# A change to a kernel

A Trainium2 kernel in raw Bass. Each change is traced through the code before it is run; then its result is given, and at the end why.

## The inputs

The reference program's inputs, by name, type and shape:

~~~text
L0_attn_x: float32 [16, 512, 128]
L0_attn_gate_w: float32 [8, 128]
L0_attn_q_w: float32 [128, 128]
L0_attn_k_w: float32 [8, 128, 128]
L0_attn_v_w: float32 [8, 128, 128]
L0_attn_fmq1_w: float32 [16, 16]
L0_attn_fmq2_w: float32 [16, 16]
L0_attn_fmk1_w: float32 [16, 16]
L0_attn_fmk2_w: float32 [16, 16]
L0_attn_norm_w: float32 [16]
L0_attn_o_w: float32 [128, 128]
L0_ffn_lin0_w: float32 [128, 128]
L0_ffn_lin0_b: float32 [128]
L0_ffn_swi1_w1: float32 [128, 128]
L0_ffn_swi1_b1: float32 [128]
L0_ffn_swi1_w2: float32 [128, 128]
L0_ffn_swi1_b2: float32 [128]
L0_ffn_gate_w: float32 [8, 128]
L0_ffn_exp_w1: float32 [8, 128, 128]
L0_ffn_exp_w3: float32 [8, 128, 128]
L0_ffn_exp_w2: float32 [8, 128, 128]
L0_ffn_sh_w1: float32 [128, 256]
L0_ffn_sh_w3: float32 [128, 256]
L0_ffn_sh_w2: float32 [256, 128]
L0_ffn_lin1_w: float32 [128, 128]
L0_ffn_lin1_b: float32 [128]
L0_ffn_swi2_w1: float32 [128, 128]
L0_ffn_swi2_b1: float32 [128]
L0_ffn_swi2_w2: float32 [128, 128]
L0_ffn_swi2_b2: float32 [128]
L0_c: float32 [16, 128]
L0_wmod: float32 [128, 768]
~~~

## The kernel

This version passes the check below. Parts that the changes do not touch are left out, as marked.

~~~python
from contextlib import ExitStack
import concourse.bass as bass
from concourse import mybir
ALU = mybir.AluOpType
ACT = mybir.ActivationFunctionType
AX = mybir.AxisListType
F32 = mybir.dt.float32
F32R = mybir.dt.float32r
BF16 = mybir.dt.bfloat16
U32 = mybir.dt.uint32
I32 = mybir.dt.int32
P = 128
D = 128
NB = 16
S = 512
NT = S // P
TILES = NB * NT
E = 8
TOPA = 2
TOPF = 4
CAP = 256
H = 8
DK = 16
C = 64
NCH = CAP // C
ROW = 2 * D
G = NB * E
# ... lines 28 to 34 left out
def past(eng, semaphore, value):
    if not isinstance(value, int) or value > 0:
        eng.wait_ge(semaphore, value)
def adaln_block(nc, x, gate_wT, q_w, k_w, v_wT, fmT, norm_c, o_wT, lin0, lin0_b, s1w1, s1b1, s1w2, s1b2, fgateT,
                ew1, ew3, ew2, shw1, shw3, shw2, lin1, lin1_b, s2w1, s2b1, s2w2, s2b2, cT, wmod, out):
    ctx = ExitStack()
    with ctx:
# ... lines 42 to 45 left out
        hs = nc.dram_tensor("routed_rows", [G * CAP, ROW], F32, kind="Internal").ap()
        halves = hs.rearrange("r (k d) -> (r k) d", k=2)
        bank = [ctx.enter_context(nc.psum_tensor(f"bank{i}", [P, 512], F32)) for i in range(8)]
        x_all = sb("x_all", [P, TILES, D])
        hq = sb("hq", [P, TILES, ROW])
# ... lines 51 to 71 left out
        wslot = sb("wslot", [P, TILES, TOPA])
        idxs = sb("idxs", [P, TILES, TOPA], U32)
        idxg = sb("idxg", [P, TILES, TOPA], U32)
# ... lines 75 to 104 left out
        EARLY = 2
# ... lines 106 to 110 left out
        s_z = [sem("first_rows_zeroed"), sem("other_rows_zeroed")]
# ... lines 112 to 157 left out
        with nc.Block() as block:
            @block.sync
            def _(sp):
# ... lines 161 to 169 left out
                zr = CAP * E * ROW // (P * ZW)
                def zero_rows(b):
                    sp.dma_start(hs[b * CAP * E:(b + 1) * CAP * E, :].rearrange("(p r) w -> p (r w)", p=P)
                                 .rearrange("p (r w) -> p r w", w=ZW),
                                 zero[:, :, :].to_broadcast([P, zr, ZW])).then_inc(s_z[b >= EARLY], 16)
                sp.wait_ge(s_zero, 1)
                for b in range(EARLY):
# ... lines 177 to 189 left out
                for b in range(EARLY, NB):
# ... lines 191 to 200 left out
            def _(pool):
# ... lines 202 to 232 left out
                link(pool.iota(erow[:, :, :], [[E * CAP, NB], [CAP, E]], base=CAP, channel_multiplier=0,
# ... lines 234 to 236 left out
            def _(act):
# ... lines 238 to 249 left out
                def step(i, u, at):
                    if at < NB:
                        act.wait_ge(s_xT, i + 1)
                        act.activation(hT[:, u, :], bank[0][:, :], ACT.Identity, bias=mods[:, 0, bass.ds(i, 1)],
                                       scale=mods[:, 1, bass.ds(i, 1)]).then_inc(s_hT, 1)
                    if at:
                        act.wait_ge(s_hb, i)
                        act.activation(hq[:, bass.ds((i - 1) * NT, NT), 0:D],
                                       bank[6][:, :].rearrange("p (i d) -> p i d", d=D), ACT.Copy).then_inc(s_hqh, 1)
                    if at < NB:
                        act.wait_ge(s_qp, i + 1)
                        past(act, s_qf, i - 1)
                        act.activation(q1s[:, u, :], bank[2 + 2 * u][:, :], ACT.Copy).then_inc(s_q1, 1)
                    if at:
                        act.wait_ge(s_qb, i)
                        act.activation(hq[:, bass.ds((i - 1) * NT, NT), D:ROW],
# ... lines 266 to 270 left out
            def _(pe):
# ... lines 272 to 289 left out
                def step(i, u, at):
                    if at < NB:
                        pe.wait_ge(s_xh, i + 1)
                        past(pe, s_hT, i)
# ... lines 294 to 296 left out
                    if at:
                        past(pe, s_lg, i - 1)
# ... lines 299 to 302 left out
                        past(pe, s_hqh, i - 1)
# ... lines 304 to 307 left out
                    if at < NB:
                        pe.wait_ge(s_hT, i + 1)
                        past(pe, s_qf, i - 1)
# ... lines 311 to 313 left out
                    if at:
                        pe.wait_ge(s_qf, i)
                        past(pe, s_hqq, i - 1)
# ... lines 317 to 327 left out
            def _(dve):
# ... lines 329 to 365 left out
                def normalise(b, u):
                    past(dve, s_xT, b - 1)
                    for k in range(NT):
                        t = b * NT + k
                        ins = dve.tensor_scalar(xh[:, u, k, :], x_all[:, t, :], mean[:, bass.ds(t, 1)],
                                                rstd[:, bass.ds(t, 1)], ALU.subtract, ALU.mult)
                    ins.then_inc(s_xh, 1)
                def step(i, u, at):
                    if at < NB - 1:
                        normalise(i + 1, 1 - u)
                    if at:
                        dve.wait_ge(s_lgp, i)
                        dve.tensor_copy(lg[:, bass.ds((i - 1) * NT, NT), :],
                                        bank[1][:, 0:NT * E].rearrange("p (i e) -> p i e", e=E)).then_inc(s_lg, 1)
                    if at < NB:
                        dve.wait_ge(s_q1, i + 1)
                        past(dve, s_qb, i - 1)
# ... lines 383 to 420 left out
                link(dve.tensor_scalar(keep, cnt, float(CAP), None, ALU.is_le))
                for i in range(NT):
                    link(dve.tensor_tensor(cb[:, :, i, :], erow[:, :, :], cb[:, :, i, :], ALU.subtract))
                for s, oh in enumerate((one, two)):
# ... lines 425 to 435 left out
                    link(dve.tensor_copy(idxs[:, :, s], row))
# ... lines 437 to 442 left out
        srow = tb("srow", [P, NT, ROW])
        sidx = tb("sidx", [P, NT * TOPA], U32)
# ... lines 445 to 449 left out
        vx = tb("vx", [P, 2, NCH, 4, 2, DK])
        att = tb("att", [P, NCH, 4, C])
        qx = tb("qx", [P, 2, NCH, 4, C])
        oTs = tb("oTs", [P, 2 * P])
        st = tb("st", [P, 3, P])
        ob = tb("ob", [P, 2, 2, P])
        s_scat = sem("rows_scattered")
        s_ld = [sem(f"rows_loaded{i}") for i in range(RING)]
        s_t = sem("rows_turned")
        s_te = sem("turned_copied")
        s_qa = sem("q_split_upper")
        s_qd = sem("q_split_lower")
        s_k = sem("k_products")
        s_ke = sem("k1_copied")
        s_kf = sem("k_features")
        s_kt = sem("k_turned")
        s_kte = sem("k_rows_copied")
        s_v = sem("values_ready")
        s_ve = sem("values_copied")
        s_vz = sem("zeros_between")
        s_s = sem("scores_ready")
        s_a = sem("scores_masked")
        s_st = sem("states_ready")
        s_stm = sem("states_masked")
        s_ste = sem("states_summed")
        s_o = sem("attended")
        s_oc = sem("attended_copied")
        s_ot = sem("attended_turned")
        s_oe = sem("attended_rows_ready")
        s_os = [sem("attended_stored0"), sem("attended_stored1")]
        gst = tb("gst", [P, NT * TOPA, D])
        gidx = tb("gidx", [P, NT * TOPA], U32)
        sqs = tb("sqs", [P, NT, D])
        ss = tb("ss", [P, NT * H])
        rr = tb("rr", [P, NT * H])
        rt = tb("rt", [P, NT * H])
        on = tb("on", [P, NT, D])
        jt = tb("jt", [P, S])
        jm = tb("jm", [P, S])
        js = tb("js", [P, S])
        h2 = tb("h2", [P, S])
        bst = tb("bst", [P, NT, 6])
        mv = tb("mv", [P, NT, 2])
        v4 = tb("v4", [P, NT])
        r4 = tb("r4", [P, NT])
        t4 = tb("t4", [P, NT])
        s_g = sem("rows_gathered")
        s_gm = sem("gathered_weighed")
        s_cc = sem("combine_chain")
        s_on = sem("heads_normalised")
        s_onT = sem("heads_turned")
        s_onc = sem("heads_copied")
        s_y = sem("projected")
        s_yc = sem("gated")
        s_yT = sem("gated_turned")
        s_x2 = sem("residual_added")
        s_nc = sem("norm_chain")
        s_fx = sem("ff_normalised")
        s_fT = sem("ff_turned")
        s_fh = sem("ff_modulated")
        s_l0 = sem("ff_linear")
        s_l0c = sem("ff_linear_copied")
        s_w1 = sem("ff_gate_product")
        s_sg = sem("ff_gate")
        s_w2 = sem("ff_up_product")
        s_h2 = sem("ff_hidden")
        s_rl = sem("router_products")
        s_rlc = sem("router_copied")
        s_hk = sem("ff_hidden_kept")
        h_all = hq[:, :, D:ROW]
        LAG = 3
        def rounds(eng, batch, end):
            for b in range(LAG):
                batch(b, b)
            with eng.Fori(LAG, NB - 2) as b:
                batch(b, LAG)
            for b in range(NB - 2, end):
                batch(b, b)
        def there(at):
            return 0 <= at < NB
# ... lines 530 to 541 stand in the diff
                    pool.drain()
# ... lines 543 to 553 stand in the diff
                    past(pool, s_gm, b)
                    pool.tensor_copy(gidx[:, :], idxg[:, bass.ds(b * NT, NT), :].rearrange("p i s -> p (i s)"))
                    pool.drain()
                    for k in range(NT * TOPA):
                        pool.indirect_dma_start(gst[:, k, :], None, halves,
                                                bass.IndirectOffsetOnAxis(gidx[:, k:k + 1], 0),
                                                bounds_check=2 * G * CAP - 1, oob_is_err=False).then_inc(s_g, 16)
                def batch(b, at):
                    if there(at - 3):
                        pool.wait_ge(s_h2, b - 2)
                        pool.tensor_copy(h_all[:, bass.ds((b - 3) * NT, NT), :],
                                         h2[:, :].rearrange("p (i d) -> p i d", d=D)).then_inc(s_hk, 1)
                    if there(at - 1):
# ... lines 567 to 574 stand in the diff
            def _(sp):
                hv = hs.rearrange("(g a p) w -> g p a w", a=2, p=P)
                ov = hs[:, 0:D].rearrange("(g a p) d -> g p a d", a=2, p=P)
                def load(g, slot):
                    sp.dma_start(rows[:, slot, :, :], hv[g]).then_inc(s_ld[slot], 16)
                def batch(b, at):
                    last = at == NB - 1
                    for e in range(E):
                        g = b * E + e
                        if not last or e < E - AHEAD - RING:
                            sp.wait_ge(s_t, g + AHEAD + 1)
                            if e == E - AHEAD - RING:
                                sp.wait_ge(s_scat, 16 * NT * TOPA * (b + 2))
                            load(g + AHEAD + RING, (e + AHEAD) % RING)
                        sp.wait_ge(s_oe, g + 1)
                        sp.dma_start(ov[g], ob[:, e % 2, :, :]).then_inc(s_os[e % 2], 16)
                sp.wait_ge(s_scat, 16 * NT * TOPA)
                for e in range(RING):
                    load(e, e)
                for e in range(AHEAD):
                    sp.wait_ge(s_t, e + 1)
                    load(RING + e, e)
                rounds(sp, batch, NB)
                for i in range(2):
                    sp.wait_ge(s_os[i], 16 * G // 2)
            @block.scalar
            def _(act):
                def turn(n, e):
                    act.wait_ge(s_t, n + 1)
                    act.activation(turned[:, e % RING, :, :].rearrange("p a c -> p (a c)"), bank[2][:, :],
                                   ACT.Copy).then_inc(s_te, 1)
                def split_q(n, e):
                    for p in (0, 1):
                        r = slice(32 * p, 32 * p + 32)
                        ins = act.activation(qx[r, e % 2, :, p, :],
                                             turned[r, e % RING, 1, :].rearrange("r (n t) -> r n t", t=C), ACT.Copy)
                    ins.then_inc(s_qa, 1)
                def first_k(n):
                    act.wait_ge(s_k, n + 1)
                    past(act, s_kf, n)
                    act.activation(k1s[:, :], bank[5][:, 0:2 * P], ACT.Copy).then_inc(s_ke, 1)
                def keep_values(n, e):
                    act.wait_ge(s_v, n + 1)
                    for par in range(2):
                        r = slice(par * C, (par + 1) * C)
                        ins = act.activation(vx[r, e % 2, :, :, par, :],
                                             bank[6][r, 0:NCH * C].rearrange("r (n p d) -> r n p d", n=NCH, d=DK),
                                             ACT.Copy)
                    ins.then_inc(s_ve, 1)
                def keep_k(n):
                    act.wait_ge(s_kt, n + 1)
                    act.activation(kr[:, :, :].rearrange("p n c -> p (n c)"), bank[4][:, 0:3 * P],
                                   ACT.Copy).then_inc(s_kte, 1)
                def keep_outputs(g):
                    act.wait_ge(s_o, g + 1)
                    act.activation(oTs[:, :], bank[7][:, 0:2 * P], ACT.Copy).then_inc(s_oc, 1)
                def output_rows(g, b, e):
                    act.wait_ge(s_ot, g + 1)
                    past(act, s_os[e % 2], 16 * (b * (E // 2) + e // 2))
                    act.activation(ob[:, e % 2, :, :].rearrange("p a c -> p (a c)"), bank[4][:, 0:2 * P],
                                   ACT.Copy).then_inc(s_oe, 1)
                def step(b, e):
                    if e == 0:
                        act.wait_ge(s_onT, b + 1)
                        act.activation(jt[:, :], bank[3][:, :], ACT.Copy).then_inc(s_onc, 1)
                    elif e == 1:
                        act.wait_ge(s_y, b + 1)
                        act.activation(jm[:, :], bank[3][:, :], ACT.Copy,
                                       scale=mods[:, 2, bass.ds(b, 1)]).then_inc(s_yc, 1)
                    elif e == 4:
                        act.wait_ge(s_fT, b + 1)
                        act.activation(jt[:, :], bank[3][:, :], ACT.Identity, bias=mods[:, 3, bass.ds(b, 1)],
                                       scale=mods[:, 4, bass.ds(b, 1)]).then_inc(s_fh, 1)
                    elif e == 5:
                        act.wait_ge(s_l0, b + 1)
                        act.activation(jm[:, :], bank[3][:, :], ACT.Identity, bias=bias[:, 0:1]).then_inc(s_l0c, 1)
                    elif e == 6:
                        act.wait_ge(s_w1, b + 1)
                        act.activation(js[:, :], bank[3][:, :], ACT.Silu, bias=bias[:, 1:2]).then_inc(s_sg, 1)
                def batch(b, at):
# ... lines 655 to 679 left out
                act.wait_ge(s_vz, 1)
# ... lines 681 to 686 left out
            def _(pe):
# ... lines 688 to 706 left out
                def turn_k(n):
                    pe.wait_ge(s_kf, n + 1)
                    past(pe, s_oe, n - 1)
# ... lines 710 to 713 left out
                def scores(g, e):
# ... lines 715 to 717 left out
                    for n in range(NCH):
                        mm = pe.matmul(bank[n // 2][:, n % 2 * 4 * C:(n % 2 + 1) * 4 * C],
                                       kx[:, n, :, :].rearrange("p r t -> p (r t)"),
                                       qx[:, e % 2, n, :, :].rearrange("p h t -> p (h t)"), start=True, stop=True)
                        if n % 2:
                            mm.then_inc(s_s, 1)
                def states(g, e):
                    pe.wait_ge(s_kte, g + 1)
                    pe.wait_ge(s_ve, g + 1)
                    past(pe, s_oc, g)
                    for m in range(NCH - 1):
                        mm = pe.matmul(bank[7][:, m * P:(m + 1) * P], kr[:, m, :],
                                       vx[:, e % 2, m, :, :, :].rearrange("p h r d -> p (h r d)"),
                                       start=True, stop=True)
                    mm.then_inc(s_st, 1)
                def attend(g, e):
# ... lines 734 to 739 left out
                    for n in range(NCH):
                        for p in range(4):
                            mm = pe.matmul(bank[7][32 * p:32 * p + 32, n * C:(n + 1) * C],
                                           vx[:, e % 2, n, p, :, :].rearrange("p r d -> p (r d)"),
# ... lines 744 to 756 left out
                def step(b, at, e):
                    if e == 0 and there(at):
                        pe.wait_ge(s_on, b + 1)
                        past(pe, s_h2, b)
# ... lines 761 to 775 left out
                    elif e == 4 and there(at):
                        pe.wait_ge(s_fx, b + 1)
                        past(pe, s_rlc, b)
# ... lines 779 to 817 left out
            def _(dve):
# ... lines 819 to 826 left out
                def split_q(n, e):
                    dve.wait_ge(s_te, n + 1)
                    for p in (2, 3):
                        r = slice(32 * p, 32 * p + 32)
                        ins = dve.tensor_copy(qx[r, e % 2, :, p, :],
# ... lines 832 to 856 left out
                def combine(b, e):
                    def link(ins):
                        combined[0] += 1
                        ins.then_inc(s_cc, 1)
                        dve.wait_ge(s_cc, COMBINE * b + combined[0])
                    gv = gst[:, :, :].rearrange("p (i s) d -> p i s d", s=TOPA)
                    o = gv[:, :, 0, :]
                    if e == 4:
                        combined[0] = 0
                        dve.wait_ge(s_g, 16 * NT * TOPA * (b + 1))
                        w = wslot[:, bass.ds(b * NT, NT), :].rearrange("p i s -> p (i s)").unsqueeze(2)
                        link(dve.tensor_tensor(gst[:, :, :], gst[:, :, :], w.to_broadcast([P, NT * TOPA, D]), ALU.mult))
                    elif e == 5:
                        link(dve.tensor_tensor(o, o, gv[:, :, 1, :], ALU.add))
                        link(dve.tensor_tensor(sqs[:, :, :], o, o, ALU.mult))
                    elif e == 6:
                        link(dve.tensor_reduce(ss[:, :], sqs[:, :, :].rearrange("p i (h d) -> p (i h) d", d=DK),
                                               AX.X, ALU.add))
                        link(dve.tensor_scalar(ss[:, :], ss[:, :], 1.0 / DK, EPS, ALU.mult, ALU.add))
                        rsqrt(link, rr[:, :], ss[:, :], rt[:, :])
                        assert combined[0] == COMBINE
                    elif e == 7:
                        past(dve, s_onT, b)
                        r = rr[:, :].rearrange("p (i h) -> p i h", h=H)
                        dve.tensor_tensor(on[:, :, :].rearrange("p i (h d) -> p i h d", d=DK),
                                          o.rearrange("p i (h d) -> p i h d", d=DK),
                                          r.unsqueeze(3).to_broadcast([P, NT, H, DK]), ALU.mult).then_inc(s_on, 1)
                        dve.wait_ge(s_on, b + 1)
                        dve.sem_inc(s_gm, 1)
                def step(b, at, e):
                    def link(ins):
                        normed[0] += 1
                        ins.then_inc(s_nc, 1)
                        dve.wait_ge(s_nc, NORM * b + normed[0])
                    if e == 2 and there(at):
                        normed[0] = 0
                        dve.wait_ge(s_yT, b + 1)
                        xb = x_all[:, bass.ds(b * NT, NT), :]
                        dve.tensor_tensor(xb, bank[3][:, :].rearrange("p (i d) -> p i d", d=D), xb,
                                          ALU.add).then_inc(s_x2, 1)
                        dve.drain()
                        for i in range(NT):
                            dve.bn_stats(bst[:, i, :], x_all[:, b * NT + i, :])
                        dve.drain()
                        for i in range(NT):
                            dve.bn_aggr(mv[:, i, :], bst[:, i, :])
                        dve.drain()
                    elif e == 3:
                        if there(at - 1):
                            dve.wait_ge(s_rl, b)
                            dve.tensor_copy(lg[:, bass.ds((b - 1) * NT, NT), :],
                                            bank[3][:, 0:NT * E].rearrange("p (i e) -> p i e", e=E)).then_inc(s_rlc, 1)
                        if there(at):
                            link(dve.tensor_scalar(v4[:, :], mv[:, :, 1], EPS, None, ALU.add))
                            rsqrt(link, r4[:, :], v4[:, :], t4[:, :])
                            assert normed[0] == NORM
                            past(dve, s_h2, b)
                            for i in range(NT):
                                ins = dve.tensor_scalar(js[:, i * D:(i + 1) * D], x_all[:, b * NT + i, :],
                                                        mv[:, i, 0:1], r4[:, i:i + 1], ALU.subtract, ALU.mult)
                            ins.then_inc(s_fx, 1)
                    elif e == 7 and there(at):
                        dve.wait_ge(s_w2, b + 1)
                        dve.wait_ge(s_sg, b + 1)
                        past(dve, s_hk, b)
                        past(dve, s_rl, b)
                        dve.scalar_tensor_tensor(out=h2[:, :], in0=bank[3][:, :], scalar=bias[:, 2:3], in1=js[:, :],
                                                 op0=ALU.add, op1=ALU.mult).then_inc(s_h2, 1)
                def batch(b, at):
                    last = at == NB - 1
                    for e in range(E):
                        g = b * E + e
                        if there(at):
                            mask_scores(g, 0)
                            mask_scores(g, 1)
                            sum_states(g, 0)
                            sum_states(g, 1)
                            sum_states(g, 2)
                            if not last or e < E - 1:
                                split_q(g + 1, e + 1)
                                k_features(g + 1)
# ... lines 938 to 943 stand in the diff
                rounds(dve, batch, NB + LAG)
        ph.close()
        pa.close()
        pf = ExitStack()
        w1p = pf.enter_context(nc.sbuf_tensor("w1p", [P, 2, E + SH, P], F32R))
        w3p = pf.enter_context(nc.sbuf_tensor("w3p", [P, 2, E + SH, P], F32R))
        w2p = pf.enter_context(nc.sbuf_tensor("w2p", [P, 2, E + SH, P], F32R))
        PASSES = ((0, 0), (1, 0), (0, 1))
        ph = ExitStack()
        fw = [tb(f"fw{i}", [P, TILES, E]) for i in range(4)]
        fa = [tb(f"fa{i}", [P, TILES]) for i in range(2)]
        s_c2 = sem("router_chain")
        s_x0 = sem("router_exponent_in")
        s_x1 = sem("router_exponent_out")
        s_wh = sem("high_parts")
        with nc.Block() as block:
            @block.gpsimd
            def _(pool):
                for n, (w, parts) in enumerate(((w1s, w1p), (w3s, w3p), (w2s, w2p))):
                    pool.wait_ge(s_wh, n + 1)
                    pool.tensor_tensor(parts[:, 1, :, :], w[:, :, :], parts[:, 0, :, :], ALU.subtract)
            @block.scalar
            def _(act):
                for w, parts in ((w1s, w1p), (w3s, w3p), (w2s, w2p)):
                    act.activation(parts[:, 0, :, :], w[:, :, :], ACT.Copy).then_inc(s_wh, 1)
                act.wait_ge(s_x0, 1)
                act.activation(fw[2][:, :, :], fw[2][:, :, :], ACT.Exp).then_inc(s_x1, 1)
            @block.vector
            def _(dve):
                count = [0]
                def link(ins):
                    count[0] += 1
                    ins.then_inc(s_c2, 1)
                    dve.wait_ge(s_c2, count[0])
                left, one, t, w = (v[:, :, :] for v in fw)
                m = fa[0][:, :]
                for k in range(TOPF):
                    src = lg[:, :, :] if k == 0 else left
                    pick(dve, link, src, one, t, m)
                    link(dve.scalar_tensor_tensor(out=left, in0=one, scalar=LOW, in1=src, op0=ALU.mult, op1=ALU.add))
                    if k == 0:
                        link(dve.tensor_copy(w, one))
                    else:
                        link(dve.tensor_tensor(w, w, one, ALU.add))
                link(dve.tensor_reduce(m, lg[:, :, :], AX.X, ALU.max))
                link(dve.tensor_tensor(t, lg[:, :, :], m.unsqueeze(2).to_broadcast([P, TILES, E]), ALU.subtract))
                dve.sem_inc(s_x0, 1)
                dve.wait_ge(s_x1, 1)
                link(dve.tensor_tensor(w, w, t, ALU.mult))
                link(dve.tensor_reduce(m, w, AX.X, ALU.add))
                link(dve.reciprocal(fa[1][:, :], m))
                link(dve.tensor_tensor(w, w, fa[1][:, :].unsqueeze(2).to_broadcast([P, TILES, E]), ALU.mult))
                for part in range(3):
                    piece = w24[:, :, part * E:(part + 1) * E]
                    link(dve.tensor_copy(piece, w))
                    if part < 2:
                        link(dve.tensor_tensor(w, w, piece, ALU.subtract))
        ph.close()
        ph = ExitStack()
        wst = tb("wst", [P, 2, NT, 3 * E], BF16)
        wTs = tb("wTs", [3 * E, 2, S], BF16)
        hp = tb("hp", [P, 2, 2, S], F32R)
        eg = tb("eg", [P, 2, S])
        ep = tb("ep", [P, 2, S])
        epp = tb("epp", [P, 2, 2, S], F32R)
        ys = tb("ys", [P, S])
        l1 = tb("l1", [P, S])
        tg = tb("tg", [P, S])
        t2 = tb("t2", [P, S])
        t3 = tb("t3", [P, S])
        fin = tb("fin", [P, 2, NT, D])
        TAIL = (2, 4, 6, 8)
        NU = E + SH
        s_hl = sem("hidden_parts")
        s_ws = sem("weights_staged")
        s_wt = sem("weights_turned")
        s_wtc = sem("weights_copied")
        s_eg = sem("expert_products")
        s_es = sem("expert_gate")
        s_eu = sem("expert_gated")
# ... lines 1024 to 1039 left out
        with nc.Block() as block:
# ... lines 1041 to 1047 left out
            def _(pool):
                def batch(b, u, first):
                    if u == 0:
                        pool.wait_ge(s_wt, b)
                    pool.tensor_copy(wst[:, u, :, :], w24[:, bass.ds(b * NT, NT), :]).then_inc(s_ws, 1)
                    past(pool, s_eg, NU * (b - 1))
                    h = h_all[:, bass.ds(b * NT, NT), :]
# ... lines 1055 to 1135 left out
            def _(act):
# ... lines 1137 to 1139 left out
                def tail(b, step):
# ... lines 1141 to 1146 left out
                    elif step == 2:
                        act.wait_ge(s_t3c, b + 1)
                        act.activation(t3[:, :], t2[:, :], ACT.Copy, scale=mods[:, 5, bass.ds(b, 1)]).then_inc(s_t4, 1)
# ... lines 1150 to 1182 left out
            def _(dve):
# ... lines 1184 to 1208 left out
                def tail(b, u, step):
# ... lines 1210 to 1213 left out
                    else:
                        dve.wait_ge(s_t5, b + 1)
                        dve.wait_ge(s_out[u], stored(b, u))
                        dve.tensor_tensor(fin[:, u, :, :], bank[7][:, :].rearrange("p (i d) -> p i d", d=D),
                                          x_all[:, bass.ds(b * NT, NT), :], ALU.add).then_inc(s_fin, 1)
# ... lines 1219 to 1261 left out
~~~

## The check

Each version is built for the chip and then run in the instruction-level simulator with its race detector on. The run must end, and the outputs must be finite and agree with the reference within bounds. A version can fail by a data race, a semaphore race, a deadlock, NaN or inf, wrong values, a read of memory that it has not written, or a refusal by the build. The simulator fills memory that was never written with NaN and refuses most reads of bytes that still belong to an earlier tile.

## Change 1, to the kernel above

~~~diff
--- before.py
+++ after.py
@@ -530,12 +530,16 @@
         with nc.Block() as block:
             @block.gpsimd
             def _(pool):
-                def scatter(b, early=False):
-                    past(pool, s_scat, 16 * NT * TOPA * b)
-                    if early:
-                        pool.wait_ge(s_z[0], 16 * EARLY)
-                    else:
-                        pool.wait_ge(s_z[1], 16 * (NB - EARLY))
+                def scatter_tile(rows_of, places):
+                    pool.indirect_dma_start(hs, bass.IndirectOffsetOnAxis(places, 0), rows_of, None,
+                                            bounds_check=G * CAP - 1, oob_is_err=False).then_inc(s_scat, 16)
+                def scatter_early(b):
+                    for i in range(NT):
+                        for s in range(TOPA):
+                            t = b * NT + i
+                            scatter_tile(hq[:, t, :], idxs[:, t, s:s + 1])
+                def scatter(b):
+                    pool.wait_ge(s_scat, 16 * NT * TOPA * b)
                     pool.tensor_copy(srow[:, :, :], hq[:, bass.ds(b * NT, NT), :])
                     pool.tensor_copy(sidx[:, :], idxs[:, bass.ds(b * NT, NT), :]
                                      .rearrange("p i s -> p (i s)"))
@@ -543,11 +547,7 @@
                     for i in range(NT):
                         for s in range(TOPA):
                             k = i * TOPA + s
-                            pool.indirect_dma_start(hs, bass.IndirectOffsetOnAxis(sidx[:, k:k + 1], 0),
-                                                    srow[:, i, :], None, bounds_check=G * CAP - 1,
-                                                    oob_is_err=False).then_inc(s_scat, 16)
-                pool.memset(vx[:, :, :, :, :, :], 0.0)
-                pool.memset(qx[:, :, :, :, :], 0.0).then_inc(s_vz, 1)
+                            scatter_tile(srow[:, i, :], sidx[:, k:k + 1])
                 def gather(b):
                     for i in range(2):
                         pool.wait_ge(s_os[i], 16 * (E // 2) * (b + 1))
@@ -567,8 +567,10 @@
                         gather(b - 1)
                     if there(at + EARLY):
                         scatter(b + EARLY)
+                pool.wait_ge(s_z[0], 16 * EARLY)
                 for b in range(EARLY):
-                    scatter(b, early=True)
+                    scatter_early(b)
+                pool.wait_ge(s_z[1], 16 * (NB - EARLY))
                 rounds(pool, batch, NB + LAG)
                 pool.wait_ge(s_scat, 16 * NT * TOPA * NB)
             @block.sync
@@ -938,6 +940,8 @@
                         step(b - 2, at - 2, e)
                         if there(at - 1) and e >= 4:
                             combine(b - 1, e)
+                dve.memset(vx[:, :, :, :, :, :], 0.0)
+                dve.memset(qx[:, :, :, :, :], 0.0).then_inc(s_vz, 1)
                 dve.wait_ge(s_vz, 1)
                 split_q(0, 0)
                 k_features(0)
~~~

### Trace

1. The diff, in order.
 - Hunk 1a: a helper `scatter_tile` issues one indirect DMA into `hs`, adding 16 to `s_scat`.
 - Hunk 1b: a new `scatter_early(b)` sends `hq[:, t, :]` with offsets `idxs[:, t, s:s + 1]`. It has no wait, no copy and no drain.
 - Hunk 1c: `scatter(b)` loses its `s_z` waits, and its `past(pool, s_scat, ...)` becomes a plain `wait_ge`.
 - Hunk 2: the staged DMAs go through the helper, and Pool's memsets of `vx` and `qx` are removed.
 - Hunk 3: the `s_z[0]` wait stands before the early loop, and the `s_z[1]` wait stands after it, before `rounds`.
 - Hunk 4: DVE now does both memsets, the second adding 1 to `s_vz`.

2. Operands of the early DMAs. `hq` is `[P, TILES, ROW]`, so `hq[:, t, :]` is `[P, 256]`, the same shape as `srow[:, i, :]`. `idxs` is `[P, TILES, TOPA]` in U32, so `idxs[:, t, s:s + 1]` is `[P, 1]`, as `sidx[:, k:k + 1]` is. In the early loop b is 0 or 1, so t = b*4 + i runs from 0 to 7, all Python integers. Each transfer takes its partitions from dim 0. Indirect DMAs belong to GPSIMD by the Trainium skill (DMA page), and Pool issues these. The shapes and the engine hold.

3. Who writes the sources before the read? `hq` is written by ScalarE and `idxs` by `link(dve.tensor_copy(idxs[:, :, s], row))`, both in the first `nc.Block()`. The old Pool copies read these same bytes at the same place in the second block. The DMAs now read them directly from the same queue position. The staging drain protected `srow` and `sidx`, which the early path does not use.

4. Could later writes overwrite `hq` while an early DMA reads it? `h_all = hq[:, :, D:ROW]` is written by Pool in `batch` when `there(at - 3)`, first at b = 3 for tiles 0 to 3. Pool has by then passed `scatter(2)` in batch 0, whose wait is 16*4*2*2 = 256. Sixteen early DMAs give exactly 16*16 = 256, so all of them have landed. `pool.wait_ge(s_scat, 16 * NT * TOPA * b)` closes it, and the same wait covers tiles 4 to 7.

5. Zeroing order. `s_z[0]` receives two DMAs of 16 and is waited at 32, before any early scatter. `s_z[1]` receives 14 and is waited at 16*14 = 224 before `rounds`, hence before `scatter(2)`. Both are full totals on separate semaphores, so no partial count passes.

6. Staging buffers over the trips. `scatter(2)` is the first user of `srow` and `sidx`. `scatter(3)` waits 384, the total of batches 0 to 2, before it overwrites them. A middle trip, b = 8 in `Fori`, runs `scatter(10)` with a wait of 1280 = 128*10. The last is b = 13, `scatter(15)`, waiting 1920. At b = 14, `there(16)` is false. The final wait is 2048 = 128*16, matching 16 batches of 8 DMAs. The counts close.

7. The moved memsets. In DVE's stream, memset `vx`, memset `qx` with `s_vz` +1, then `dve.wait_ge(s_vz, 1)` and `split_q(0, 0)`. DVE's own writes to `qx` therefore follow completion. ScalarE has `act.wait_ge(s_vz, 1)` before its `split_q(0, 0)`. Only the second memset signals. Is `vx` covered? The Trainium skill's TensorE page gives VectorE a strict FIFO queue, and its VectorE page has the next op start only after the pipe empties. Writes of the first memset thus precede the second's completion signal. Both buffers are SBUF, legal for DVE. PE reads `vx` only behind `s_ve` and `qx` behind later work, though its `qx` waits are in left-out lines. `s_vz` still gets a single increment.

8. What waits went away with the removed code? The old `scatter(1)` began with `past(pool, s_scat, 128)`. It guarded `srow` and `sidx`, and the early path no longer needs that. It also kept batch 1's increments from starting until `s_scat` stood at 128. Does some other engine rely on this?

9. SP reads `s_scat` before its first loads:
 `sp.wait_ge(s_scat, 16 * NT * TOPA)`, which is 128, followed by `for e in range(RING): load(e, e)`.
 The loads read `hv[g]`, rows of `hs` for batch 0, and the wait is meant to say that all eight scatters of batch 0 have landed. Pool now issues t = 0..3 with s = 0, 1 (eight DMAs, batch 0) and then t = 4..7 (eight more, batch 1) with nothing between. Sixteen DMAs are in flight on `s_scat`, able to add 256.

10. Can batch 1 supply part of the 128? By the Trainium skill's DMA page, an SWDGE DMA has all 16 SDMA engines each post +1 as their share lands, the engines finish independently, and two DMAs in flight on one semaphore can let a wait pass before the earlier one has landed. Example: SDMA engine 5 is late by its share of the eighth DMA. The first eight DMAs have posted 127. Another engine finishes its share of DMA nine and posts 1. The count is 128, SP passes, and `load(0, 0)` may read rows whose data is not there. Queue position does not help, since issue order is no completion order across the 16 engines.

11. Does anything else order SP behind batch 0? The loads' only preceding gate in SP's printed stream is that wait. SP's later `s_t` and `s_oe` waits depend on the loads themselves. The suspicion stands: the value 128 can be met by different sets of increments, and the read of `hs` is then unordered with a scatter into it.

12. The other SP wait, `sp.wait_ge(s_scat, 16 * NT * TOPA * (b + 2))`, for b = 0 is 256. Increments beyond 256 come only from `scatter(2)` and the later scatters, issued after Pool itself has seen 256. For b = 1, 384 is likewise guarded by `scatter(3)`. For b = 14, 2048 is the grand total. These are sound, and only the 128 wait is exposed.

13. Gathers: `gather(b)` waits both `s_os` semaphores and `s_gm`, unaltered, and `s_g` is counted as before. Pool neighbours `gidx` copy and drain are unchanged. No new cyclic wait appears: the early DMAs need only `s_z[0]`, fed by the earlier block, and DVE's memsets need nothing.

14. Weighing. Operands, totals, staging reuse, `hq` overwrite and the memset move all close. The fault is `sp.wait_ge(s_scat, 128)` with sixteen unordered DMAs outstanding on the one semaphore. The consequent race on `hs` follows from it, but the ambiguous wait is met first and exists whatever the timing. The residual doubt is whether the check treats completions of one queue as ordered. The forecast is a semaphore race at SP's first wait.

Verdict before the run: it fails with a semaphore race (chance of passing: 12 in 100).

### Result

The version failed with a semaphore race.

~~~text
SemaphoreRace: SP (I-1562) waits for semaphore $135 rows_scattered >= 128, which can be met by Pool (I-1163) (incremented it to 16), Pool (I-1166) (incremented it to 32), Pool (I-1169) (incremented it to 48), Pool (I-1172) (incremented it to 64), Pool (I-1175) (incremented it to 80), Pool (I-1178) (incremented it to 96), Pool (I-1181) (incremented it to 112), Pool (I-1184) (incremented it to 128) and also by Pool (I-1187) (incremented it to 144), Pool (I-1190) (incremented it to 160), Pool (I-1193) (incremented it to 176), Pool (I-1196) (incremented it to 192), Pool (I-1199) (incremented it to 208), Pool (I-1202) (incremented it to 224), Pool (I-1205) (incremented it to 240), Pool (I-1208) (incremented it to 256): on hardware the wait may pass after either.
~~~

## Trying a fix

Steps 9 and 10 found this fault. SP's wait I-1562 for 128 counts Pool's I-1163 to I-1184, batch 0; I-1187 to I-1208 are batch 1, unordered since `scatter_early` has no wait. Restoring that one wait on Pool orders batch 1 after batch 0.

~~~diff
--- before.py
+++ after.py
@@ -535,4 +535,5 @@
                                             bounds_check=G * CAP - 1, oob_is_err=False).then_inc(s_scat, 16)
                 def scatter_early(b):
+                    past(pool, s_scat, 16 * NT * TOPA * b)
                     for i in range(NT):
                         for s in range(TOPA):
~~~

For b = 0 `past` emits nothing; for b = 1 Pool waits for 128, which only the eight batch 0 DMAs can supply. Batch 1 then follows the increments that SP counts. Totals 256, 384 and 2048 stay, no buffer is added, and the wait depends on nothing from SP. The direct sources and their offsets remain. The residual risk is a hidden objection to the direct `idxs` offsets or to the unsignalled `vx` memset on DVE. Chance of passing: 88 in 100.

The patched version passed the check.

The run confirms that the restored wait removes the semaphore race; the patched version was not run on a chip. The patch cures the fault and gives up the overlap of batch 1's scatters with batch 0's. The direct sources and DVE's memsets remain, though no run tested either alone. "The wait depends on nothing from SP" is too broad: the early DMAs need `s_z[0]`, which SP's `zero_rows` DMAs raise.

## Why change 1 failed

The rule is in the Trainium skill's DMA page: SDMA engines finish independently, so a later DMA on the same semaphore can fill the count before an earlier one has landed. Before the change, `past(pool, s_scat, 16 * NT * TOPA * b)` in `scatter` protected SP's wait.

A chip could be harmed too: `load(e, e)` could read rows of `hs` before batch 0's data arrives. That stale read was not run.

The trace in hindsight. The forecast was right, by the right cause. Steps 8 to 10 decided it, and they hold. The counts 224, 256, 384, 1280, 1920 and 2048 recount correctly.

Step 7 is false in "the next op start only after the pipe empties": the Trainium skill's VectorE page says a next op that is not held starts earlier. By its model the `qx` memset, with no input and the same output start quadrant as the `vx` memset, is not held. The patched version passed with that pair unchanged, which settles nothing about the chip.

Step 7 also left PE's `qx` waits to unprinted lines. The message settles step 14's doubt: for this wait, the checker does not treat the increments of one queue's DMAs on `s_scat` as ordered.

To carry over. When a change drops a wait between batches of DMAs that share one completion semaphore, look for every wait on an intermediate total and check that each increment which the wait does not count is ordered after that wait, or after the increments that the wait counts.
